# A change to a kernel

A Trainium2 kernel in raw Bass. Each change is traced through the code before it is run; then its result is given, and at the end why.

## The inputs

From the reference program:

~~~python
kernel_name = 'mk_vit_tower_cls_d2_tok_img1024_r4_776dd8'
~~~

The reference program's inputs, by name, type and shape:

~~~text
x: float32 [16, 3, 256, 256]
cls_tok: float32 [1, 1, 256]
L0_tok_learnable_weights: float32 [3]
L0_attn_Wq: float32 [256, 256]
L0_attn_Wk: float32 [256, 64]
L0_attn_Wv: float32 [256, 64]
L0_attn_Wo: float32 [256, 256]
L0_ffn_router_w: float32 [256, 4]
L0_ffn_router_b: float32 [4]
L0_ffn_w1: float32 [4, 256, 1024]
L0_ffn_w3: float32 [4, 256, 1024]
L0_ffn_w2: float32 [4, 1024, 256]
L1_attn_W_kqv: float32 [256, 768]
L1_attn_b_kqv: float32 [768]
L1_attn_W_proj: float32 [256, 256]
L1_attn_b_proj: float32 [256]
L1_attn_slopes: float32 [16]
L1_ffn_w_gate: float32 [1024, 256]
L1_ffn_w_up: float32 [1024, 256]
L1_ffn_w_down: float32 [256, 1024]
~~~

## The kernel

This version passes the check below. Parts that the changes do not touch are left out, as marked.

~~~python
import itertools
from contextlib import ExitStack
import numpy as np
import concourse.bass as bass
from concourse import mybir
ALU = mybir.AluOpType
ACT = mybir.ActivationFunctionType
AX = mybir.AxisListType
F32 = mybir.dt.float32
F16 = mybir.dt.float16
BF16 = mybir.dt.bfloat16
P = 128
B, CH, HW = 16, 3, 256
D = HW
NT = 2 * B + 1
CLS = 2 * B
# ... lines 17 to 20 left out
STEPS = B
CR = 16
# ... lines 23 to 25 left out
def run_steps(eng, step, count=STEPS):
    pairs = (count - 1) // 2
    with eng.Fori(0, pairs) as it:
        step(it * 2, 0, False)
        step(it * 2 + 1, 1, False)
    for n in range(2 * pairs, count):
        step(n, n % 2, n == count - 1)
# ... lines 33 to 35 left out
    def sb(self, name, shape, dt):
        return self.ctx.enter_context(self.nc.sbuf_tensor(f"{self.stage}_{name}", shape, dt))
    def ps(self, name, shape, dt=F32):
        return self.ctx.enter_context(self.nc.psum_tensor(f"{self.stage}_{name}", shape, dt))
    def sem(self, name):
        sem = self.ctx.enter_context(self.nc.semaphore(f"{self.stage}_{name}"))
        self.sems.append(sem)
        return sem
# ... lines 44 to 69 left out
def tokenizer(nc, H, ST, XS, x, cls_tok, learn, bands, less, cw):
    with ExitStack() as ctx:
        s = Scope(nc, ctx, "tok")
        X = s.sb("X", [P, B, CH, 2, HW], F32)
        BAND = s.sb("BAND", [P, 2, len(FILTERS), HW], F16)
        LESS = s.sb("LESS", [P, P], F16)
        CW = s.sb("CW", [P, 2, HW], F32)
        M = s.sb("M", [P, 6, 2, HW], F32)
# ... lines 78 to 83 left out
        SUMS = s.sb("SUMS", [P, 3, 6], F32)
# ... lines 85 to 103 left out
        rows_zero = s.sem("expert_rows_zeroed")
        prob = s.sem("prob_ready")
        prob16 = s.sem("prob_rounded")
        split = s.sem("prob_split")
# ... lines 108 to 135 left out
        def _(sp):
            def load(n, par):
                for c in range(CH):
                    sp.dma_start(X[:, n, c], x_v[n, :, c]).then_inc(x_in[par], 16)
            load(0, 0)
            sp.dma_start(BAND[:], bands).then_inc(const_in, 16)
            sp.dma_start(LESS[:], less).then_inc(const_in, 16)
            sp.dma_start(CW[:], cw).then_inc(const_in, 16)
            load(1, 1)
            sp.dma_start(CLSROW[:], cls_tok[0].broadcast_to([B, D])).then_inc(small_in, 16)
            sp.dma_start(LW[:], learn.rearrange("(a c) -> a c", a=1).broadcast_to([P, CH])).then_inc(small_in, 16)
            with sp.Fori(1, B // 2) as it:
                for par in range(2):
# ... lines 149 to 157 stand in the diff
            for half in (MH, ML):
                pool.memset(half[:, :, :, 0:PAD], 0.0).then_inc(pads, 1)
                pool.memset(half[:, :, :, PAD + HW:WP], 0.0).then_inc(pads, 1)
            pool.memset(ONES[:], 1.0).then_inc(pads, 1)
            pool.memset(ZERO[:], 0.0).then_inc(pads, 1)
            def halves(n, par, first):
                for c in range(CH):
                    k, j = n * 3 + c, 3 * par + c
                    pool.wait_ge(prob, k + 1)
                    if not first:
                        pool.wait_ge(e_full, CR + k - 5)
                    pool.tensor_copy(MH[:, j, :, PAD:PAD + HW], M[:, j]).then_inc(prob16, 1)
                    pool.wait_ge(prob16, k + 1)
                    pool.tensor_tensor(ML[:, j, :, PAD:PAD + HW], M[:, j], MH[:, j, :, PAD:PAD + HW], ALU.subtract).then_inc(split, 1)
# ... lines 172 to 177 left out
        def _(act):
            act.sem_inc(edge, CR)
            act.sem_inc(sq, CR)
            act.sem_inc(v_hi, CR)
            def sigmoids(n, par):
                act.wait_ge(x_in[par], (n - par) * (8 * CH) + 16 * CH)
                for c in range(CH):
                    k, j = n * 3 + c, 3 * par + c
                    act.wait_ge(split, CR + k - 5)
                    nc.scalar.activation(M[:, j], X[:, n, c], ACT.Sigmoid).then_inc(prob, 1)
            def high(k, j):
                q = j % 2
                act.wait_ge(b_full, k + 1)
                act.wait_ge(e_full, CR + k - 1)
                nc.scalar.activation(VH[:, q], PB[:, :, HW:512], ACT.Copy).then_inc(v_hi, 1)
            def squares(k, j):
                q = j % 2
                act.wait_ge(a_full, k + 1)
                act.wait_ge(edge, CR + k - 1)
                nc.scalar.activation(G2[:, q], PA[q][:].rearrange("p w (f h) -> p w f h", f=2), ACT.Square).then_inc(sq, 1)
            def root(k, j):
                q = j % 2
                act.wait_ge(e2, k + 1)
                nc.scalar.activation(G2[:, q, :, 1], G2[:, q, :, 0], ACT.Sqrt, accum_out=SUMS[:, 0, j:j + 1]).then_inc(edge, 1)
            sigmoids(0, 0)
            high(0, 0)
            def scale_first(n):
                act.wait_ge(weights, n + 1)
                nc.scalar.activation(H[:, bass.ds(n * 2, 2), :], X[:, n, 0], ACT.Copy, scale=WT[:, n, 0:1]).then_inc(first_in, 1)
            def step(n, par, first, last):
                for c in range(CH):
# ... lines 209 to 212 left out
                    if c == 0:
                        act.wait_ge(comb, CR + n - 1)
# ... lines 215 to 219 left out
                if first:
                    act.wait_ge(learn_step, 1)
                    nc.scalar.activation(LE[:], LW[:], ACT.Exp, bias=LS[:, 0:1], accum_out=LS[:, 1:2]).then_inc(exps, 1)
# ... lines 223 to 395 left out
class Stats:
    def __init__(self, s, ST):
        self.ST = ST
        self.MEAN = s.sb("MEAN", [P, NT], F32)
# ... lines 400 to 402 left out
        self.RSTD = s.sb("RSTD", [P, NT], F32)
        self.stat = s.sem("stat_step")
        self.std = s.sem("std_ready")
    def vector(self, nc, dve):
        ST, MEAN, DIFF, VAR, stat = self.ST, self.MEAN, self.DIFF, self.VAR, self.stat
# ... lines 408 to 422 left out
GT = 3
GRPS = NT // GT
GC = GT * P
WS = 64.0
NH, HD = 16, 16
NPAIR = NH // 2
NGRP = NH // 4
VW = 2 * HD
KEY = HW
# ... lines 432 to 439 left out
class Banks:
    def __init__(self, s, place, order):
        self.R = s.ps("BANKS", [P, 6, 512])
        self.place = {use: tuple(int(b) for b in banks) for banks, uses in place.items() for use in uses.split()}
# ... lines 444 to 468 left out
    def at(self, use):
# ... lines 470 to 474 left out
def image_steps(step, first=None):
# ... lines 476 to 481 left out
def attention(nc, stage, H, ST, w, wo, sel_q, sel_k, ident, blockdiag, stack_q, stack_k, rope=None, alibi=None, chosen=None):
    causal = alibi is not None
    NKV = 16 if causal else 4
    KP = NPAIR if causal else NKV
    KR = P if causal else NKV * HD
    KC = NKV * HD // KR
# ... lines 488 to 492 left out
    NV = NKV * HD
# ... lines 494 to 497 left out
    with ExitStack() as ctx:
# ... lines 499 to 511 left out
        ROWQ, ROWK = s.sb("ROWQ", [P, KEY], F32), s.sb("ROWK", [P, KEY], F32)
# ... lines 513 to 520 left out
        R = s.sb("R", [P, 2, KEY], F32)
        RH, RL = s.sb("RH", [P, 2, KEY], F16), s.sb("RL", [P, 2, KEY], F16)
        RK = s.sb("RK", [KR, KC, KEY], F32)
# ... lines 524 to 530 left out
        QSC = s.sb("QSC", [P, NPAIR, B], F16)
        KSC = s.sb("KSC", [P, KP, B], F16)
        QBA = s.sb("QBA", [P, B, 4 * NH], F16)
# ... lines 534 to 547 left out
        PT = s.sb("PT", [P, 4, 2, 2 * KEY], F32)
        PC = s.sb("PC", [P, 2, KEY], F32)
        PQ = s.sb("PQ", [NH, 2, KEY + 1], F32)
        NB = s.sb("NB", [NH, 2, 4], F32)
        PQT = s.sb("PQT", [P, 2, NH], F32)
        OM = s.sb("OM", [NH, 2, NH, HD], F32)
        RD = s.sb("RD", [P, 2, NH], F32)
# ... lines 555 to 558 left out
        NMR = s.sb("NMR", [P, NT], F32)
        firsts_ = [(RAW[:], w.rearrange("(k p) f -> p k f", p=P)), (ROWQ[:], stack_q), (ROWK[:], stack_k)]
        consts = [(SELK[:], sel_k), (MBD[:], blockdiag), (RAWO[:], wo.rearrange("(k p) f -> p k f", p=P))]
        if causal:
# ... lines 563 to 568 left out
            BCOL = s.sb("BCOL", [P, 3, 2], F32)
# ... lines 570 to 575 left out
            YG = s.sb("YG", [P, 2, 2, 2, D], F32)
# ... lines 577 to 580 left out
        else:
            TRIG = s.sb("TRIG", [P, 2, 2, KEY], F32)
# ... lines 583 to 589 left out
        st = Stats(s, ST)
# ... lines 591 to 637 left out
        rl = s.sem("r_low")
# ... lines 639 to 676 left out
        slots.read = {"TX": (xe, 1, 1), "PROJ": (r if causal else rot, 1, 1), "KP": (rk if causal else tk, 1, 1), "VP": (v1, 1, 1), "CLS": (nb if causal else pq, 1, 1),
                      "MAX": (mt, 1, 1), "STC": (pc, 1, 1), "SUMS": (on, 2, 2), "PQT": (pqt, 1, 1), "OQ": (om, 3, 1),
                      "OT": (otl if causal else occ, 1, 1), "Y": (added, 1, 1)}
# ... lines 680 to 825 left out
            def first(n):
                if causal and n == -3:
                    expert_rows(1)
                if n == -2:
                    clear_keys()
# ... lines 831 to 938 left out
            def first(n):
                if n == (-3 if causal else -2):
                    weights_high()
                if n == -2:
                    cls_normal_keep()
                if n == -1:
                    cls_high()
# ... lines 946 to 1004 left out
        def _(pe):
# ... lines 1006 to 1017 left out
            def select(out, pairs):
                for i, (sel, hl) in enumerate(pairs):
                    mm = nc.tensor.matmul(out, sel, hl, start=(i == 0), stop=(i == len(pairs) - 1), skip_group_check=True)
                return mm
# ... lines 1022 to 1326 left out
            def first(n):
                if n == -2:
                    cls_turn()
                    cls_products()
                if n == -1:
                    cls_stacks()
# ... lines 1333 to 1337 left out
        def _(dve):
# ... lines 1339 to 1343 left out
            def add_experts(m):
                dve.wait_ge(yg[1 if m < 0 else m % 2], 32 if m < 0 else 64 * (m // 2 + 1) + 32 * (m % 2))
                for i, rows, buf, t in row_tiles(m):
                    ins = nc.vector.scalar_tensor_tensor(out=H[0:rows, i, :], in0=YG[0:rows, buf, t, 0, :], scalar=GAB[0:rows, 0, i:i + 1], in1=H[0:rows, i, :],
# ... lines 1348 to 1353 left out
            def row_statistics(m):
                c = slice(CLS, NT) if m < 0 else slice(2 * m, 2 * m + 2)
                dve.wait_ge(both_rows, 1 if m < 0 else 2 * m + 3)
                for i, rows, buf, t in row_tiles(m):
                    ins = nc.vector.bn_stats(ST[:, i, :], H[:, i, :])
# ... lines 1359 to 1383 left out
            def bias_rows():
                steps = [0]
                def link(ins):
                    steps[0] += 1
                    ins.then_inc(bias_step, 1)
                    dve.wait_ge(bias_step, steps[0])
# ... lines 1390 to 1415 left out
            def cls_stacks():
# ... lines 1417 to 1434 left out
                for par in range(2):
                    rows = slice(64 * par, 64 * par + 64)
                    keys = KSC[rows].rearrange("p q b -> p b q")
                    for j in range(NPAIR // KP):
                        nc.vector.tensor_copy(KBC[rows, :, :, par].rearrange("p b (q j) -> p b q j", q=KP)[:, :, :, j], keys)
                        for copy in (0, 64):
                            ins = nc.vector.tensor_scalar(flat[rows, :, par + copy + 130 * j::130 * NPAIR // KP], keys, ROWK[rows, 0:1], None, ALU.add)
                    if not causal:
                        for j in range(2):
                            ins = nc.vector.tensor_copy(QBA[rows, :, 2 * j + par::20], QSC[rows].rearrange("p (i j) b -> p j b i", j=2)[:, j])
                ins.then_inc(blk, 1)
            def rotate(m):
                dve.wait_ge(proj, m + 1)
                slot = slots.at("PROJ")
                if causal:
                    after(dve, rl, m)
                    for c in range(2):
                        ins = nc.vector.tensor_scalar(R[:, c], slot[:, 0, c * KEY:(c + 1) * KEY], 1.0 / WS, BCOL[:, 1, c:c + 1], ALU.mult, ALU.add)
# ... lines 1453 to 1456 left out
                for c in range(2):
                    ins = nc.vector.tensor_tensor(T2[:, c], slot[:, 0, (1 - c) * KEY:(2 - c) * KEY], TRIG[:, 1, c], ALU.mult)
                ins.then_inc(rot, 1)
            def rotate_keys(m):
                dve.wait_ge(kp_, m + 1)
                slot = slots.at("KP")
                if causal:
                    after(dve, rkl, m)
                    for c in range(2):
                        ins = nc.vector.tensor_scalar(RK[:, c], slot[:, 0, c * KEY:(c + 1) * KEY], 1.0 / WS, BCOL[:, 0, c:c + 1], ALU.mult, ALU.add)
# ... lines 1467 to 1470 left out
            def values(m, par):
# ... lines 1472 to 1477 left out
                for c in range(2):
                    ins = nc.vector.scalar_tensor_tensor(out=V1[:, par, c, :, 0:HD], in0=slot[:, 0, c * NV:(c + 1) * NV].rearrange("p (g d) -> p g d", d=HD), scalar=1.0 / WS,
# ... lines 1480 to 1492 left out
            def score_max(m, u):
# ... lines 1494 to 1499 left out
                if causal and c == 0:
                    first, src = 4 * g, slot[:].rearrange("p a (h t) -> p a h t", t=P)
                else:
                    first, src = 2 * g, slot[:].rearrange("p a (h t) -> p a h t", t=KEY)
# ... lines 1504 to 1566 left out
            def first(n):
                if n == -3:
                    nc.vector.memset(ZK[:], 0.0).then_inc(zk, 1)
                    if causal:
                        bias_rows()
                        experts_in(-1)
                        experts_in(0)
                        row_scales(-1)
                        row_scales(0)
                    dve.wait_ge(f_in, NFIRST)
                    query_rows(0)
                    key_rows(0)
                    dve.wait_ge(whigh, 1)
                    nc.vector.scalar_tensor_tensor(out=WL[:], in0=RAW[:], scalar=WS, in1=WH[:], op0=ALU.mult, op1=ALU.subtract).then_inc(wlow, 1)
                if n == -2:
                    query_rows(1)
                    key_rows(1)
                    cls_columns()
                if n == -1:
                    query_rows(2)
                    key_rows(2)
                    dve.wait_ge(whigh, 2)
                    nc.vector.scalar_tensor_tensor(out=WOL[:], in0=RAWO[:], scalar=WS, in1=WOH[:], op0=ALU.mult, op1=ALU.subtract).then_inc(wlow, 1)
                    cls_stacks()
# ... lines 1591 to 1651 left out
            image_steps(step, first)
            if not causal:
                dve.wait_ge(occ, B)
            dve.sem_inc(och, 1)
            dve.wait_ge(och, 2)
            nc.vector.tensor_tensor(OCL[:], OC[:], OCH[:], ALU.subtract).then_inc(och, 1)
            dve.wait_ge(yf, B + 1)
            nc.vector.scalar_tensor_tensor(out=H[0:B, CLS, :], in0=PO[0:B, 0, 0:D], scalar=1.0 / WS, in1=H[0:B, CLS, :], op0=ALU.mult, op1=ALU.add).then_inc(added, 1)
            dve.wait_ge(added, B + 1)
            nc.vector.bn_stats(ST[:, CLS, :], H[:, CLS, :])
E4, F = 4, 1024
# ... lines 1663 to 1670 stand in the diff
        for j in range(2):
            step(j, j)
        with eng.Fori(0, (NBLK - 4) // 2) as it:
            step(it * 2 + 2, 0)
            step(it * 2 + 3, 1)
        for j in range(NBLK - 2, NBLK):
            step(j, j % 2)
    return run
def experts(nc, H, ST, XS, YS, SLOTI, GAB, ident, router_w, router_b, w1, w3, w2, moe_sq, moe_rows):
    with ExitStack() as ctx:
# ... lines 1681 to 1683 left out
        W1H, W1L, W3H, W3L, W2H, W2L = (s.sb(n, [P, E4 * 2048], F16) for n in ("W1H", "W1L", "W3H", "W3L", "W2H", "W2L"))
        XN = s.sb("XN", [P, NT, D], F32)
        flat = XN[:].rearrange("p n d -> p (n d)")
# ... lines 1687 to 1691 left out
        XTL = flat[:, 6656:7168].bitcast(F16).rearrange("p (a k t) -> p a k t", a=2, k=2)
        XTF = s.sb("XTF", [P, 2, 2, GC], F32)
        XG = s.sb("XG", [P, 2, 2, D], F32)
# ... lines 1695 to 1724 stand in the diff
        raw_in = [s.sem("raw_in0"), s.sem("raw_in1")]
        wh = s.sem("weights_high")
        wl = s.sem("weights_low")
        norm = s.sem("norm_ready")
        turned = s.sem("turned")
# ... lines 1730 to 1738 stand in the diff
        xt = s.sem("x_turned")
        xh = s.sem("x_high")
        xl = s.sem("x_low")
# ... lines 1742 to 1749 left out
        ys = [s.sem("y_out0"), s.sem("y_out1")]
        NM = 3 * E4
# ... lines 1752 to 1757 left out
            return w2[e].rearrange("(k p) f -> p k f", p=P)
        def halves(m):
            e, kind = m // 3, m % 3
# ... lines 1761 to 1766 stand in the diff
            sp.dma_start(RW[:], router_w.rearrange("(k p) e -> p k e", p=P)).then_inc(c_in, 16)
            sp.dma_start(RB[:], router_b.rearrange("(a e) -> a e", a=1).broadcast_to([P, E4])).then_inc(c_in, 16)
            sp.dma_start(SQF[:], moe_sq).then_inc(c_in, 16)
            sp.dma_start(RC[:], moe_rows).then_inc(c_in, 16)
            for m in range(NM):
# ... lines 1772 to 1780 stand in the diff
            load(0, 0)
            load(1, 1)
            def step(j, par):
                if not isinstance(j, int) or j + 2 < NBLK:
                    sp.wait_ge(xt, j + 1)
                    load(j + 2, par)
                if not isinstance(j, int) or j >= 1:
                    store(j - 1, 1 - par)
            block_steps(step)(sp)
            store(NBLK - 1, (NBLK - 1) % 2)
            sp.wait_ge(ys[0], 16 * (NBLK // 2))
# ... lines 1792 to 1803 stand in the diff
            st.scalar(nc, act)
            def keep(n, par, last):
# ... lines 1806 to 1817 stand in the diff
            def silu(j, fp):
                act.wait_ge(h1, j * 4 + fp + 1)
                if not isinstance(j, int) or j * 4 + fp >= 2:
                    act.wait_ge(prod, j * 4 + fp - 1)
                nc.scalar.activation(SG[:, fp % 2], P13[:, fp % 2], ACT.Silu, scale=1.0 / WS).then_inc(sg, 1)
# ... lines 1823 to 1827 left out
            def y_copy(j, par):
                act.wait_ge(yf, j + 1)
                if not isinstance(j, int) or j >= 2:
                    act.wait_ge(ys[par], (j - par) * 8)
                nc.scalar.activation(YB[:, par], PY[par][:], ACT.Copy).then_inc(yc, 1)
# ... lines 1833 to 1849 left out
        def _(pe):
            pe.wait_ge(c_in, 16 * 5)
            def logits(n, par, last):
                pe.wait_ge(norm, n + 1)
                pe.wait_ge(xtf, CR + n - 1)
                for t in range(GT):
                    for k in range(2):
                        mm = nc.tensor.transpose(P13[:, 2 * par + k, t * P:(t + 1) * P], XN[:, n * GT + t, k * P:(k + 1) * P], ID[:])
                mm.then_inc(turned, 1)
                pe.wait_ge(xtf, CR + n + 1)
# ... lines 1860 to 1876 stand in the diff
                pe.wait_ge(xg[par], (j - par) * 8 + 16)
                if not isinstance(j, int) or j >= 1:
                    pe.wait_ge(xl, j)
                for c in range(2):
                    for k in range(2):
# ... lines 1882 to 1888 stand in the diff
                    if not isinstance(j, int) or u >= 2:
                        pe.wait_ge(used, u - 1)
                    for i in range(2):
                        n = 0
                        for k in range(2):
                            at = bass.ds(e * 2048 + (k * F + (2 * fp + i) * P), P)
                            for W, X in ((WH, XTH), (WH, XTL), (WL, XTH)):
                                mm = nc.tensor.matmul(P13[:, b0 + fp % 2, i * BS:(i + 1) * BS], W[:, at], X[:, par, k], start=(n == 0), stop=(n == 5), skip_group_check=True)
                                n += 1
                    mm.then_inc(done, 1)
            def down(j, par, t, e):
# ... lines 1900 to 1904 left out
                for f in range(FC):
                    at = bass.ds(e * 2048 + f * D, D)
# ... lines 1907 to 1929 left out
            e = expert(NBLK - 1)
            for t in range(2):
                down(NBLK - 1, (NBLK - 1) % 2, t, e)
# ... lines 1933 to 2014 stand in the diff
            def product(j, fp):
                dve.wait_ge(sg, j * 4 + fp + 1)
                dve.wait_ge(h3, j * 4 + fp + 1)
                if not isinstance(j, int) or j * 4 + fp >= 2:
                    dve.wait_ge(gl, j * 4 + fp - 1)
                nc.vector.scalar_tensor_tensor(out=GF[:, fp % 2], in0=P13[:, 2 + fp % 2], scalar=1.0 / WS, in1=SG[:, fp % 2], op0=ALU.mult, op1=ALU.mult).then_inc(prod, 1)
            def low(j, par, fp):
                dve.wait_ge(gh, j * 4 + fp + 1)
                nc.vector.tensor_tensor(GL[:, par, 2 * fp:2 * fp + 2], GF[:, fp % 2].rearrange("p (f t) -> p f t", f=2), GH[:, par, 2 * fp:2 * fp + 2], ALU.subtract).then_inc(gl, 1)
# ... lines 2024 to 2036 left out
def bit_ffn(nc, H, ST, wg, wu, wd, ident, out):
    with ExitStack() as ctx:
# ... lines 2039 to 2048 left out
        XA = s.sb("XA", [P, NT, D], F32)
        XM = s.sb("XM", [P, NT], F32)
        XS = s.sb("XS", [P, NT], F32)
        XG = s.sb("XG", [P, 2, NT], F32)
# ... lines 2053 to 2066 left out
        PT = s.ps("PT", [P, FC, P], BF16)
        PY = s.ps("PY", [P, 512])
        PM = s.ps("PM", [P, 512])
        st = Stats(s, ST)
# ... lines 2071 to 2108 left out
        def _(sp):
# ... lines 2110 to 2112 left out
            for t in range(NT):
# ... lines 2114 to 2116 left out
                else:
                    first = 1 + (t % 2) * P
# ... lines 2119 to 2236 left out
        def _(dve):
            st.vector(nc, dve)
            for i in range(NT):
                ins = nc.vector.tensor_scalar(XA[:, i], H[:, i, :], st.MEAN[:, i:i + 1], st.RSTD[:, i:i + 1], ALU.subtract, ALU.mult)
                if i == 2 or i == NT - 1:
                    ins.then_inc(xa, 1)
            def x_scales(g):
                t = XPARTS[g]
                dve.wait_ge(xa, 1 if g == 0 else 2)
                nc.vector.tensor_reduce(XM[:, t], XA[:, t], AX.X, ALU.max, apply_absolute_value=True).then_inc(q1, 1)
# ... lines 2247 to 2249 left out
                nc.vector.reciprocal(XS[:, t], XW[:, t]).then_inc(q1, 1)
                for m in range(2):
                    nc.vector.tensor_scalar(XG[:, m, t], XW[:, t], WMEAN[:, m:m + 1], None, ALU.mult).then_inc(q1, 1)
            def weight_levels(m):
                dve.wait_ge(wr, m + 1)
                nc.vector.tensor_scalar(RAW[:, m], RAW[:, m], MAGIC, 1.0, ALU.subtract, ALU.min).then_inc(wq, 1)
# ... lines 2256 to 2260 left out
            nc.vector.reciprocal(WINV[:, 0:3], WMEAN[:, 0:3]).then_inc(wscale, 1)
# ... lines 2262 to 2264 left out
            def product(t):
# ... lines 2266 to 2272 left out
                nc.vector.tensor_reduce(Q2[:, par, 0:1], U[:, par], AX.X, ALU.max, apply_absolute_value=True).then_inc(q2, 1)
# ... lines 2274 to 2276 left out
                nc.vector.reciprocal(Q2[:, par, 2:3], Q2[:, par, 1:2]).then_inc(q2, 1)
                nc.vector.tensor_scalar(WORTH[:, t:t + 1], Q2[:, par, 1:2], WMEAN[:, 2:3], None, ALU.mult).then_inc(q2, 1)
            def add(t):
                dve.wait_ge(q2, 4 * t + 4)
                dve.wait_ge(yf, t + 1)
                nc.vector.scalar_tensor_tensor(out=H[:, t, :], in0=PY[:, 0:D], scalar=WORTH[:, t:t + 1], in1=H[:, t, :], op0=ALU.mult, op1=ALU.add).then_inc(yd, 1)
# ... lines 2283 to 2293 left out
def vit_tower(nc, x, cls_tok, learn, bands, less, cw, w_at0, wo_at0, sel_q, sel_k0, sel_k1, blockdiag, stack_q0, stack_q1, stack_k, trig_q, trig_k,
              w_at1, b_at1, b_cols, wo_at1, bo_at1, slopes, positions, masks, ident, router_w, router_b, w1, w3, w2, wg, wu, wd, moe_sq, moe_rows, out):
    with ExitStack() as ctx:
# ... lines 2297 to 2303 stand in the diff
        attention(nc, "at0", H, ST, w_at0, wo_at0, sel_q, sel_k0, ident, blockdiag, stack_q0, stack_k, rope=(trig_q, trig_k))
        experts(nc, H, ST, XS, YS, SLOTI, GAB, ident, router_w, router_b, w1, w3, w2, moe_sq, moe_rows)
        attention(nc, "at1", H, ST, w_at1, wo_at1, sel_q, sel_k1, ident, blockdiag, stack_q1, stack_k,
                  alibi=(slopes, positions, b_at1, b_cols, bo_at1, masks), chosen=(YS, SLOTI, GAB))
        bit_ffn(nc, H, ST, wg, wu, wd, ident, out)
def band(taps):
    full, reach = np.zeros((HW, HW), np.float32), len(taps) // 2
# ... lines 2311 to 2316 left out
    a, par, d, i = np.meshgrid(np.arange(2), np.arange(2), np.arange(HD), np.arange(4), indexing="ij")
    return ((2 * (2 * i + a) + par) * HD + d).reshape(-1)
def rope_order():
    c, par, d, p = np.meshgrid(np.arange(2), np.arange(2), np.arange(HD // 2), np.arange(NPAIR), indexing="ij")
# ... lines 2321 to 2323 left out
def shape_constants():
# ... lines 2325 to 2330 left out
    def select(rows_in, high, low):
        m = np.zeros((rows_in, 2, 4, P), np.float16)
        for i in range(4):
            for par in range(2):
                for d in range(HD):
                    src = d * 4 + i if rows_in < P else par * 64 + d * 4 + i
                    for blk in high:
                        m[src, 0, i, 64 * par + blk * HD + d] = 1
                    for blk in low:
                        m[src, 1, i, 64 * par + blk * HD + d] = 1
        return m
    c["sel_q"] = np.zeros((P, 2, 2, NPAIR, P), np.float16)
    for half, par, d, p in itertools.product(range(2), range(2), range(HD // 2), range(NPAIR)):
# ... lines 2344 to 2354 left out
    def tables(feature):
        sign = np.where(feature % 2 == 0, -1.0, 1.0)[..., None]
        a = ang[feature // 2].astype(np.float64)
        return np.stack([np.cos(a), sign * np.sin(a)]).astype(np.float32) / np.float32(WS)
    c["trig_q"] = tables(rope_order().reshape(2, P)).transpose(2, 0, 1, 3).copy()
    c["trig_k"] = tables(np.repeat(pair_rows(), 4)).transpose(1, 0, 2).copy()
    c["positions"] = np.tile(4.0 * (np.append(np.arange(1, KEY + 1), 0) - 128), (P, 1)).astype(np.float32)
    c["stack_q0"], c["stack_q1"], c["stack_k"] = (np.zeros((P, KEY), np.float32) for _ in range(3))
    for par in range(2):
        c["stack_q1"][64 * par + 48:64 * par + 50] = 1
        c["stack_k"][64 * par + 50:64 * par + 52] = [[-a] for a in MS]
# ... lines 2366 to 2372 stand in the diff
          "router_b": "L0_ffn_router_b", "w1": "L0_ffn_w1", "w3": "L0_ffn_w3", "w2": "L0_ffn_w2", "wo_at0": "L0_attn_Wo",
          "w_at1": "L1_attn_W_kqv", "b_at1": "L1_attn_b_kqv", "wo_at1": "L1_attn_W_proj", "bo_at1": "L1_attn_b_proj"}
_TURNED = {"wg": "L1_ffn_w_gate", "wu": "L1_ffn_w_up", "wd": "L1_ffn_w_down"}
def kernel(**inputs):
# ... lines 2377 to 2379 left out
    given = {k: np.ascontiguousarray(inputs[v]) for k, v in _NAMES.items()}
    given.update({k: np.ascontiguousarray(np.asarray(inputs[v]).T) for k, v in _TURNED.items()})
    wq, wk, wv = (np.asarray(inputs[f"L0_attn_W{n}"]) for n in "qkv")
    pairs = lambda a: a.reshape(a.shape[0], -1, 2)[:, :, ::-1].reshape(a.shape)
# ... lines 2384 to 2397 left out
~~~

## The check

Each version is built for the chip and then run in the instruction-level simulator with its race detector on. The run must end, and the outputs must be finite and agree with the reference within bounds. A version can fail by a data race, a semaphore race, a deadlock, NaN or inf, wrong values, a read of memory that it has not written, or a refusal by the build. The simulator fills memory that was never written with NaN and refuses most reads of bytes that still belong to an earlier tile. The race detector takes semaphore waits and drains, with what follows from them, as order. Queue order serves between TensorE's matmuls and transposes, except in the row-tile case below; on another engine it does not order a compute instruction's write after an earlier compute instruction's read, whatever the distance. It also counts as data races, when nothing orders them, two engines on one PSUM bank and 32-partition quadrant, reads included; two matmuls from different row tiles of one tiling mode into one bank and quadrant; and two Pool instructions in which different Q7 cores both read or both write the same 16 partitions, the cores being counted from each operand's start partition. A wait on an engine's compute instruction covers its earlier compute instructions. Most reads of SBUF or PSUM bytes last written under another tensor's name are refused, padding included.

## Change 1, to the kernel above

~~~diff
--- before.py
+++ after.py
@@ -149,9 +149,9 @@
                     sp.wait_ge(x_in[par], it * 16 * CH)
                     load(it * 2 + par, par)
             sp.wait_ge(pads, 6)
-            with sp.Fori(0, NBLK) as j:
+            with sp.Fori(0, ROWS // BS) as j:
                 sp.dma_start(XS[bass.ds(j * BS, BS), :].rearrange("(c p) d -> p c d", p=P), ZERO[:]).then_inc(rows_zero, 16)
-            sp.wait_ge(rows_zero, 16 * NBLK)
+            sp.wait_ge(rows_zero, 16 * (ROWS // BS))
         @block.gpsimd
         def _(pool):
             pool.sem_inc(split, CR)
@@ -1663,8 +1663,8 @@
 FC = F // P
 BS = 2 * P
 NBLK = 36
-ROWS = NBLK * BS
-BIG = 1.0e6
+REG = 17 * BS
+ROWS = E4 * REG
 MAGIC = 12582912.0
 def block_steps(step):
     def run(eng):
@@ -1695,30 +1695,40 @@
         YB = s.sb("YB", [P, 2, 2 * D], F32)
         SQF = s.sb("SQF", [P, 2, P], F32)
         SQ = s.sb("SQ", [P, 2, P], F16)
-        RC = s.sb("RC", [P, NBLK + NT], F32)
+        RC = s.sb("RC", [P, NBLK + NT + 5 * E4], F32)
         RW = s.sb("RW", [P, 2, E4], F32)
         RB = s.sb("RB", [P, E4], F32)
         LG = s.sb("LG", [P, NT, E4], F32)
-        PR = s.sb("PR", [P, NT, E4], F32)
+        LESS = s.sb("LESS", [P, 2, GT, E4, E4], F32)
         RK = s.sb("RK", [P, NT, E4], F32)
-        GE = s.sb("GE", [P, NT], F32)
+        M = s.sb("M", [P, NT, E4], F16)
+        SEL = s.sb("SEL", [P, 2, NT, E4], F32)
+        PICK = s.sb("PICK", [P, 2, GT, E4], F32)
+        SLOT = s.sb("SLOT", [P, 2, NT], F32)
+        SLOTX = s.sb("SLOTX", [P, 2, NT], mybir.dt.int32)
+        BACK = s.sb("BACK", [P, E4], F32)
+        LESSY = s.sb("LESSY", [P, 2, NT], F32)
+        PICKY = s.sb("PICKY", [P, 2, NT, E4], F32)
+        EREG = s.sb("EREG", [P, E4], F16)
+        GD = s.sb("GD", [P, NT, E4], F32)
+        DD = s.sb("DD", [P, NT], F32)
+        EX = s.sb("EX", [P, NT], F32)
         RD = s.sb("RD", [P, NT], F32)
-        GATE = s.sb("GATE", [P, NT, E4], F32)
-        M = s.sb("M", [P, NT, E4], F32)
-        SUMS = s.sb("SUMS", [P, 2, 32 + NT, E4], F32)
-        TOT16 = s.sb("TOT16", [P, E4], F16)
-        CNT = s.sb("CNT", [P, 2, E4], F32)
+        NB = s.sb("NB", [P, E4], F32)
+        STEP = s.sb("STEP", [P, E4], F32)
         CUM = s.sb("CUM", [P, E4], F32)
-        NB = s.sb("NB", [P, E4], F32)
-        BASE = s.sb("BASE", [P, E4], F32)
-        OFF = s.sb("OFF", [P, NBLK], F32)
-        TAB = s.sb("TAB", [P, NBLK], mybir.dt.int32)
-        SLOT = s.sb("SLOT", [P, 2, NT], F32)
+        OFF = s.sb("OFF", [P, 2, NBLK], F32)
+        HOP = s.sb("HOP", [P, NBLK], F32)
+        TAB = s.sb("TAB", [P, 2, NBLK], mybir.dt.int32)
         JJ, VALID = RC[:, 0:NBLK], RC[:, NBLK:NBLK + NT]
+        TIE = RC[:, NBLK + NT:NBLK + NT + E4 * E4].rearrange("p (n j i) -> p n j i", n=1, j=E4).broadcast_to([P, GT, E4, E4])
+        REGION = RC[:, NBLK + NT + E4 * E4:]
         P13 = s.ps("P13", [P, 4, 512])
         PT = s.ps("PT", [P, 2, BS])
         PY = [s.ps(f"PY{k}", [P, 2 * D]) for k in range(2)]
         PR_ = s.ps("PL", [P, 512])
+        R = PY[0][:, 0:NT * E4].rearrange("p (n e) -> p n e", e=E4)
+        RL = (PT[:, 0], PR_)
         st = Stats(s, ST)
         c_in = s.sem("const_in")
         sq16 = s.sem("sq_rounded")
@@ -1730,9 +1740,12 @@
         xtf = s.sem("turned_kept")
         rl = s.sem("router_logits")
         rex = s.sem("router_exp")
-        gated = s.sem("gate_step")
+        step_done = s.sem("choice_step")
+        chosen = s.sem("experts_chosen")
         ranked = s.sem("ranks_summed")
+        counted = s.sem("slots_counted")
         slots = s.sem("slots_ready")
+        apart = s.sem("logits_apart")
         table = s.sem("table_ready")
         scattered = s.sem("rows_scattered")
         xg = [s.sem("x_in0"), s.sem("x_in1")]
@@ -1761,6 +1774,8 @@
             return [a[:, e * 2048:(e + 1) * 2048] for a in ((W1H, W1L), (W3H, W3L), (W2H, W2L))[kind]]
         def rows(of, at):
             return of[bass.ds(at, BS), :].rearrange("(c p) d -> p c d", p=P)
+        def tiles(g):
+            return slice(g * GT, (g + 1) * GT)
         @block.sync
         def _(sp):
             sp.dma_start(ID[:], ident).then_inc(c_in, 16)
@@ -1772,9 +1787,12 @@
                 if m >= 2:
                     sp.wait_ge(wl, m - 1)
                 sp.dma_start(RAW[:, m % 2].rearrange("p (k f) -> p k f", k=FC if m % 3 == 2 else 2), source(m)).then_inc(raw_in[m % 2], 16)
+            sp.wait_ge(table, 1)
             sp.wait_ge(scattered, 16 * NSCAT)
+            def first(j):
+                return sp.value_load(TAB[0:1, 1, bass.ds(j, 1)], min_val=0, max_val=ROWS - BS)
             def load(j, par):
-                sp.dma_start(XG[:, par], rows(XS, j * BS)).then_inc(xg[par], 16)
+                sp.dma_start(XG[:, par], rows(XS, first(j))).then_inc(xg[par], 16)
             def store(j, par):
                 sp.wait_ge(yc, j + 1)
                 sp.dma_start(rows(YS, j * BS), YB[:, par].rearrange("p (c d) -> p c d", c=2)).then_inc(ys[par], 16)
@@ -1792,12 +1810,13 @@
             sp.wait_ge(ys[1], 16 * (NBLK // 2))
         @block.gpsimd
         def _(pool):
-            pool.wait_ge(slots, 1)
-            pool.wait_ge(norm, GRPS)
             for i in range(NT):
+                if i % GT == 0:
+                    pool.wait_ge(norm, i // GT + 1)
+                    pool.wait_ge(slots, i // GT + 1)
                 n = B if i == CLS else P
                 for a in range(2):
-                    pool.indirect_dma_start(out=XS[:, :], out_offset=bass.IndirectOffsetOnAxis(ap=SLOTI[0:n, a, i:i + 1], axis=0),
+                    pool.indirect_dma_start(out=XS[:, :], out_offset=bass.IndirectOffsetOnAxis(ap=SLOTX[0:n, a, i:i + 1], axis=0),
                                             in_=XN[0:n, i, :], in_offset=None).then_inc(scattered, 16)
         @block.scalar
         def _(act):
@@ -1806,12 +1825,16 @@
                 act.wait_ge(turned, n + 1)
                 act.wait_ge(rl, CR + n - 1)
                 nc.scalar.activation(XTF[:, par], P13[:, 2 * par:2 * par + 2, 0:GC], ACT.Copy).then_inc(xtf, 1)
-            run_steps(act, keep, GRPS)
-            act.wait_ge(gated, 2)
-            nc.scalar.activation(PR[:], PR[:], ACT.Exp).then_inc(rex, 1)
-            for m in range(NM):
+            def high_weights(m):
                 act.wait_ge(raw_in[m % 2], 16 * (m // 2 + 1))
                 nc.scalar.activation(halves(m)[0], RAW[:, m % 2], ACT.Copy, scale=WS).then_inc(wh, 1)
+            ahead = {3: (0,), 4: (1,), 5: (2,), 6: (3,), 7: (4, 5), 8: (6,), 9: (7,), 10: range(8, NM)}
+            for g in range(GRPS):
+                keep(g, g % 2, False)
+                for m in ahead.get(g, ()):
+                    high_weights(m)
+            act.wait_ge(apart, 1)
+            nc.scalar.activation(EX[:], DD[:], ACT.Exp).then_inc(rex, 1)
             def x_high(j, par):
                 act.wait_ge(xt, j + 1)
                 nc.scalar.activation(XTH[:, par], PT[:], ACT.Copy).then_inc(xh, 1)
@@ -1860,17 +1883,29 @@
                 for t in range(GT):
                     i = n * GT + t
                     for k in range(2):
-                        mm = nc.tensor.matmul(PR_[:, bass.ds(i * E4, E4)], XTF[:, par, k, t * P:(t + 1) * P], RW[:, k], start=(k == 0), stop=(k == 1), skip_group_check=True)
+                        mm = nc.tensor.matmul(RL[par][:, t * E4:(t + 1) * E4], XTF[:, par, k, t * P:(t + 1) * P], RW[:, k], start=(k == 0), stop=(k == 1), skip_group_check=True)
                 mm.then_inc(rl, 1)
             pe.sem_inc(rl, CR)
             pe.sem_inc(xtf, CR)
-            for n in range(GRPS):
+            def rank(g):
+                a, b = g * GT, (g + 1) * GT
+                pe.wait_ge(chosen, g + 1)
+                nc.tensor.matmul(R[:, a:b], SQ[:, 0], M[:, a:b], start=True, stop=False, skip_group_check=True)
+                nc.tensor.matmul(R[:, a:b], SQ[:, 1], EREG[:].rearrange("p (n e) -> p n e", n=1).broadcast_to([P, GT, E4]), start=False, stop=(g == 0), skip_group_check=True)
+                for t in range(b - 1):
+                    at = max(a, t + 1)
+                    mm = nc.tensor.matmul(R[:, at:b], SQ[:, 1], M[:, t:t + 1].broadcast_to([P, b - at, E4]), start=False, stop=(t == b - 2), skip_group_check=True)
+                mm.then_inc(ranked, 1)
+                for t in range(a, b):
+                    mm = nc.tensor.matmul(PY[1][:, 0:E4], SQ[:, 1], M[:, t], start=(t == 0), stop=(t == NT - 1), skip_group_check=True)
+                if b == NT:
+                    mm.then_inc(counted, 1)
+            pe.wait_ge(sq16, 3)
+            logits(0, 0, False)
+            for n in range(1, GRPS):
                 logits(n, n % 2, False)
-            pe.wait_ge(ranked, 1)
-            pe.wait_ge(sq16, 1)
-            for a in range(2):
-                mm = nc.tensor.matmul(PR_[:, 256 + a * E4:256 + (a + 1) * E4], SQ[:, a], TOT16[:], start=(a == 0), stop=(a == 1), skip_group_check=True)
-            mm.then_inc(ranked, 1)
+                rank(n - 1)
+            rank(GRPS - 1)
             pe.wait_ge(wl, NM)
             pe.wait_ge(table, 1)
             def turn(j, par):
@@ -1882,7 +1917,7 @@
                         mm = nc.tensor.transpose(PT[:, k, c * P:(c + 1) * P], XG[:, par, c, k * P:(k + 1) * P], ID[:])
                 mm.then_inc(xt, 1)
             def expert(j):
-                return pe.value_load(TAB[0:1, bass.ds(j, 1)], min_val=0, max_val=E4 - 1)
+                return pe.value_load(TAB[0:1, 0, bass.ds(j, 1)], min_val=0, max_val=E4 - 1)
             def up(j, par, fp, e):
                 u = j * 4 + fp
                 for b0, WH, WL, done, used in ((0, W1H, W1L, h1, sg), (2, W3H, W3L, h3, prod)):
@@ -1933,82 +1968,98 @@
         @block.vector
         def _(dve):
             st.vector(nc, dve)
-            with dve.Fori(0, GRPS) as m:
-                for t in range(GT):
-                    i = m * GT + t
-                    ins = nc.vector.tensor_scalar(XN[:, i], H[:, i, :], st.MEAN[:, bass.ds(i, 1)], st.RSTD[:, bass.ds(i, 1)], ALU.subtract, ALU.mult)
+            def normalise(g):
+                for i in range(g * GT, (g + 1) * GT):
+                    ins = nc.vector.tensor_scalar(XN[:, i], H[:, i, :], st.MEAN[:, i:i + 1], st.RSTD[:, i:i + 1], ALU.subtract, ALU.mult)
                 ins.then_inc(norm, 1)
+            normalise(0)
             dve.wait_ge(c_in, 16 * 5)
-            nc.vector.memset(SUMS[:, :, 0:32], 0.0).then_inc(sq16, 1)
             nc.vector.tensor_copy(SQ[:], SQF[:]).then_inc(sq16, 1)
-            dve.wait_ge(rl, CR + GRPS)
+            nc.vector.tensor_copy(EREG[:], REGION).then_inc(sq16, 1)
+            nc.vector.memset(OFF[:, 0], 0.0).then_inc(sq16, 1)
+            normalise(1)
             count = [0]
             def link(ins):
                 count[0] += 1
-                ins.then_inc(gated, 1)
-                dve.wait_ge(gated, count[0])
-            def over(a):
-                return a[:].rearrange("p (n e) -> p n e", e=1).broadcast_to([P, NT, E4])
+                ins.then_inc(step_done, 1)
+                dve.wait_ge(step_done, count[0])
             def each(a):
-                return a.rearrange("p (n e) -> p n e", n=1).broadcast_to([P, NT, E4])
-            logits = PR_[:, 0:NT * E4].rearrange("p (n e) -> p n e", e=E4)
-            nc.vector.tensor_tensor(LG[:], logits, each(RB[:]), ALU.add).then_inc(rl, 1)
-            dve.wait_ge(rl, CR + GRPS + 1)
-            link(nc.vector.tensor_reduce(GE[:], LG[:], AX.X, ALU.max))
-            nc.vector.tensor_tensor(PR[:], LG[:], over(GE), ALU.subtract).then_inc(gated, 1)
-            count[0] += 1
-            dve.wait_ge(rex, 1)
-            link(nc.vector.tensor_reduce(GE[:], PR[:], AX.X, ALU.add))
-            link(nc.vector.reciprocal(RD[:], GE[:]))
-            link(nc.vector.tensor_tensor(PR[:], PR[:], over(RD), ALU.mult))
-            link(nc.vector.memset(RK[:], 0.0))
-            for i in range(E4):
-                for j in range(i + 1, E4):
-                    link(nc.vector.tensor_tensor(GE[:], PR[:, :, i], PR[:, :, j], ALU.is_ge))
-                    link(nc.vector.tensor_tensor(RK[:, :, j], RK[:, :, j], GE[:], ALU.add))
-                    link(nc.vector.scalar_tensor_tensor(out=RK[:, :, i], in0=RK[:, :, i], scalar=1.0, in1=GE[:], op0=ALU.add, op1=ALU.subtract))
-            nc.vector.scalar_tensor_tensor(out=PR[:], in0=RK[:], scalar=1.5, in1=PR[:], op0=ALU.is_lt, op1=ALU.mult).then_inc(gated, 1)
-            count[0] += 1
-            link(nc.vector.scalar_tensor_tensor(out=M[:], in0=RK[:], scalar=1.5, in1=over(VALID), op0=ALU.is_lt, op1=ALU.mult))
-            nc.vector.tensor_copy(SUMS[:, 0, 32:], M[:]).then_inc(gated, 1)
-            nc.vector.tensor_reduce(GE[:], PR[:], AX.X, ALU.add).then_inc(gated, 1)
-            count[0] += 2
-            dve.wait_ge(gated, count[0])
-            for k, d in enumerate((1, 2, 4, 8, 16, 32)):
-                link(nc.vector.tensor_tensor(SUMS[:, (k + 1) % 2, 32:], SUMS[:, k % 2, 32:], SUMS[:, k % 2, 32 - d:32 + NT - d], ALU.add))
-            nc.vector.tensor_copy(TOT16[:], SUMS[:, 0, 32 + NT - 1]).then_inc(ranked, 1)
-            link(nc.vector.reciprocal(RD[:], GE[:]))
-            link(nc.vector.tensor_scalar(RD[:], RD[:], 1.0 / WS, None, ALU.mult))
-            link(nc.vector.tensor_tensor(GATE[:], PR[:], over(RD), ALU.mult))
-            dve.wait_ge(ranked, 2)
-            link(nc.vector.tensor_copy(CNT[:], PR_[:, 256:256 + 2 * E4].rearrange("p (a e) -> p a e", a=2)))
-            link(nc.vector.tensor_scalar(NB[:], CNT[:, 1], 1.0 / BS, 127.5 / BS, ALU.mult, ALU.add))
-            link(nc.vector.tensor_scalar(NB[:], NB[:], MAGIC, None, ALU.add))
-            link(nc.vector.tensor_scalar(NB[:], NB[:], MAGIC, None, ALU.subtract))
-            link(nc.vector.tensor_copy(CUM[:], NB[:]))
-            for e in range(1, E4):
-                link(nc.vector.tensor_tensor(CUM[:, e:e + 1], CUM[:, e:e + 1], CUM[:, e - 1:e], ALU.add))
-            link(nc.vector.tensor_tensor(BASE[:], CUM[:], NB[:], ALU.subtract))
-            link(nc.vector.scalar_tensor_tensor(out=BASE[:], in0=BASE[:], scalar=float(BS), in1=CNT[:, 0], op0=ALU.mult, op1=ALU.add))
-            link(nc.vector.tensor_tensor(SUMS[:, 1, 32:], SUMS[:, 0, 32:], M[:], ALU.subtract))
-            link(nc.vector.tensor_tensor(SUMS[:, 0, 32:], SUMS[:, 1, 32:], each(BASE[:]), ALU.add))
-            for a, sign, pick in ((0, -BIG, ALU.min), (1, BIG, ALU.max)):
-                link(nc.vector.scalar_tensor_tensor(out=SUMS[:, 1, 32:], in0=M[:], scalar=sign, in1=SUMS[:, 0, 32:], op0=ALU.mult, op1=ALU.add))
-                link(nc.vector.tensor_reduce(SLOT[:, a], SUMS[:, 1, 32:], AX.X, pick))
-                link(nc.vector.tensor_scalar(SLOTI[:, a], SLOT[:, a], -sign, None, ALU.add))
-                link(nc.vector.tensor_tensor(PR[:], SUMS[:, 1, 32:], SLOT[:, a].rearrange("p (n e) -> p n e", e=1).broadcast_to([P, NT, E4]), ALU.is_equal))
-                link(nc.vector.tensor_tensor(PR[:], PR[:], GATE[:], ALU.mult))
-                link(nc.vector.tensor_reduce(GAB[:, a], PR[:], AX.X, ALU.add))
-            dve.sem_inc(slots, 1)
-            link(nc.vector.memset(OFF[:], 0.0))
-            for e in range(E4 - 1):
-                link(nc.vector.scalar_tensor_tensor(out=OFF[:], in0=JJ, scalar=CUM[:, e:e + 1], in1=OFF[:], op0=ALU.is_ge, op1=ALU.add))
-            link(nc.vector.tensor_copy(TAB[:], OFF[:]))
-            dve.sem_inc(table, 1)
-            for m in range(NM):
+                return a.rearrange("p (n e) -> p n e", n=1).broadcast_to([P, GT, E4])
+            def choose(g):
+                now = tiles(g)
+                lg = LG[:, now]
+                dve.wait_ge(rl, CR + g + 1)
+                link(nc.vector.tensor_tensor(lg, RL[g % 2][:, 0:GT * E4].rearrange("p (n e) -> p n e", e=E4), each(RB[:]), ALU.add))
+                link(nc.vector.tensor_tensor(LESS[:, 0], lg.rearrange("p n (j i) -> p n j i", j=1).broadcast_to([P, GT, E4, E4]),
+                                             lg.rearrange("p n (j i) -> p n j i", i=1).broadcast_to([P, GT, E4, E4]), ALU.subtract))
+                link(nc.vector.tensor_tensor(LESS[:, 1], LESS[:, 0], TIE, ALU.is_ge))
+                link(nc.vector.tensor_reduce(RK[:, now], LESS[:, 1], AX.X, ALU.add))
+                nc.vector.scalar_tensor_tensor(out=M[:, now], in0=RK[:, now], scalar=1.5, in1=VALID[:, now].rearrange("p (n e) -> p n e", e=1).broadcast_to([P, GT, E4]), op0=ALU.is_lt, op1=ALU.mult).then_inc(chosen, 1)
+                for a in range(2):
+                    nc.vector.tensor_scalar(SEL[:, a, now], RK[:, now], float(a), None, ALU.is_equal).then_inc(step_done, 1)
+                count[0] += 2
+            def place(g):
+                now = tiles(g)
+                dve.wait_ge(step_done, count[0])
+                dve.wait_ge(ranked, g + 1)
+                for a in range(2):
+                    nc.vector.tensor_tensor(PICK[:, a], R[:, now], SEL[:, a, now], ALU.mult).then_inc(step_done, 1)
+                count[0] += 2
+                dve.wait_ge(step_done, count[0])
+                link(nc.vector.tensor_reduce(SLOT[:, :, now], PICK[:], AX.X, ALU.add))
+                nc.vector.tensor_copy(SLOTX[:, :, now], SLOT[:, :, now]).then_inc(slots, 1)
+            def split(m):
                 hi, lo = halves(m)
                 dve.wait_ge(wh, m + 1)
                 nc.vector.scalar_tensor_tensor(out=lo, in0=RAW[:, m % 2], scalar=WS, in1=hi, op0=ALU.mult, op1=ALU.subtract).then_inc(wl, 1)
+            splits = {1: (0,), 2: (1,), 3: (2,), 4: (3,), 5: (4, 5), 6: (6,), 7: (7,), 8: (8,), 9: (9, 10)}
+            for g in range(GRPS):
+                choose(g)
+                if g + 2 < GRPS:
+                    normalise(g + 2)
+                place(g)
+                for m in splits.get(g, ()):
+                    split(m)
+            dve.wait_ge(counted, 1)
+            link(nc.vector.tensor_scalar(NB[:], PY[1][:, 0:E4], 1.0 / BS, 127.5 / BS, ALU.mult, ALU.add))
+            link(nc.vector.tensor_scalar(NB[:], NB[:], MAGIC, None, ALU.add))
+            link(nc.vector.tensor_scalar(NB[:], NB[:], MAGIC, None, ALU.subtract))
+            nc.vector.tensor_copy(CUM[:], NB[:]).then_inc(step_done, 1)
+            nc.vector.tensor_scalar(STEP[:], NB[:], -float(BS), float(REG), ALU.mult, ALU.add).then_inc(step_done, 1)
+            nc.vector.tensor_scalar(OFF[:, 1], JJ, float(BS), None, ALU.mult).then_inc(step_done, 1)
+            count[0] += 3
+            dve.wait_ge(step_done, count[0])
+            for e in range(1, E4 - 1):
+                link(nc.vector.tensor_tensor(CUM[:, e:e + 1], CUM[:, e:e + 1], CUM[:, e - 1:e], ALU.add))
+            for e in range(E4 - 1):
+                nc.vector.tensor_scalar(HOP[:], JJ, CUM[:, e:e + 1], STEP[:, e:e + 1], ALU.is_ge, ALU.mult).then_inc(step_done, 1)
+                nc.vector.scalar_tensor_tensor(out=OFF[:, 0], in0=JJ, scalar=CUM[:, e:e + 1], in1=OFF[:, 0], op0=ALU.is_ge, op1=ALU.add).then_inc(step_done, 1)
+                count[0] += 2
+                dve.wait_ge(step_done, count[0])
+                link(nc.vector.tensor_tensor(OFF[:, 1], OFF[:, 1], HOP[:], ALU.add))
+            link(nc.vector.tensor_scalar(OFF[:, 1], OFF[:, 1], float(ROWS - BS), None, ALU.min))
+            nc.vector.tensor_copy(TAB[:], OFF[:]).then_inc(table, 1)
+            nc.vector.memset(BACK[:, 0:1], 0.0).then_inc(step_done, 1)
+            count[0] += 1
+            link(nc.vector.tensor_copy(BACK[:, 1:2], STEP[:, 0:1]))
+            for e in range(2, E4):
+                link(nc.vector.tensor_tensor(BACK[:, e:e + 1], BACK[:, e - 1:e], STEP[:, e - 1:e], ALU.add))
+            for a in range(2):
+                nc.vector.tensor_tensor(PICKY[:, a], SEL[:, a], BACK[:].rearrange("p (n e) -> p n e", n=1).broadcast_to([P, NT, E4]), ALU.mult).then_inc(step_done, 1)
+            count[0] += 2
+            dve.wait_ge(step_done, count[0])
+            link(nc.vector.tensor_reduce(LESSY[:], PICKY[:], AX.X, ALU.add))
+            nc.vector.tensor_tensor(SLOTI[:], SLOT[:], LESSY[:], ALU.subtract)
+            link(nc.vector.tensor_tensor(GD[:], SEL[:, 1], SEL[:, 0], ALU.subtract))
+            link(nc.vector.tensor_tensor(GD[:], GD[:], LG[:], ALU.mult))
+            nc.vector.tensor_reduce(DD[:], GD[:], AX.X, ALU.add).then_inc(apart, 1)
+            split(NM - 1)
+            dve.wait_ge(rex, 1)
+            link(nc.vector.tensor_scalar(RD[:], EX[:], 1.0, None, ALU.add))
+            link(nc.vector.reciprocal(RD[:], RD[:]))
+            link(nc.vector.tensor_scalar(RD[:], RD[:], 1.0 / WS, None, ALU.mult))
+            nc.vector.tensor_copy(GAB[:, 0], RD[:])
+            nc.vector.tensor_tensor(GAB[:, 1], RD[:], EX[:], ALU.mult)
             def x_low(j, par):
                 dve.wait_ge(xh, j + 1)
                 nc.vector.tensor_tensor(XTL[:, par], PT[:], XTH[:, par], ALU.subtract).then_inc(xl, 1)
@@ -2297,7 +2348,7 @@
         H = ctx.enter_context(nc.sbuf_tensor("H", [P, NT, D], F32))
         ST = ctx.enter_context(nc.sbuf_tensor("ST", [P, NT, 6], F32))
         XS = nc.dram_tensor("moe_xs", (ROWS, D), F32).ap()
-        YS = nc.dram_tensor("moe_ys", (ROWS, D), F32).ap()
+        YS = nc.dram_tensor("moe_ys", (NBLK * BS, D), F32).ap()
         SLOTI = ctx.enter_context(nc.sbuf_tensor("SLOTI", [P, 2, NT], mybir.dt.int32))
         GAB = ctx.enter_context(nc.sbuf_tensor("GAB", [P, 2, NT], F32))
         tokenizer(nc, H, ST, XS, x, cls_tok, learn, bands, less, cw)
@@ -2366,7 +2417,10 @@
     q, k = np.arange(P)[:, None], np.arange(P)[None, :]
     c["moe_sq"] = np.stack([np.triu(np.ones((P, P)), 1), np.ones((P, P))], 1).astype(np.float32)
     valid = (np.arange(NT)[None, :] < CLS) | (np.arange(P)[:, None] < B)
-    c["moe_rows"] = np.concatenate([np.tile(np.arange(NBLK), (P, 1)), valid], 1).astype(np.float32)
+    e = np.arange(E4)
+    tie = np.select([e[None, :] < e[:, None], e[None, :] > e[:, None]], [0.0, 1.2e-38], 3e38)
+    every = lambda a: np.tile(a.reshape(1, -1), (P, 1))
+    c["moe_rows"] = np.concatenate([every(np.arange(NBLK)), valid, every(tie), every(e * (REG // P))], 1).astype(np.float32)
     c["masks"] = np.stack([np.where(k > q, -1e30, 0), np.where(q > k, -1e30, 0)], 1).astype(np.float32)
     return c
 _NAMES = {"x": "x", "cls_tok": "cls_tok", "learn": "L0_tok_learnable_weights", "router_w": "L0_ffn_router_w",
~~~

### Trace

1. Hunks in order.
 - Tokenizer: the zeroing loop of `XS` and its wait go from `NBLK` (36) to `ROWS // BS`.
 - Constants: `REG = 17 * BS` = 4352, `ROWS = E4 * REG` = 17408; `BIG` goes.
 - Buffers: `RC` widens; `LESS`, `SEL`, `PICK`, `SLOTX`, `BACK`, `STEP`, `HOP` and others are new; `M` becomes F16; `OFF` and `TAB` gain a plane. PSUM views: `R` in `PY[0]`, `RL = (PT[:, 0], PR_)`.
 - Semaphores: `step_done`, `chosen`, `counted`, `apart` replace `gated`.
 - SP: waits for `table`, loads `XS` at a value from `TAB[0:1, 1, ...]`.
 - Pool: scatters per group through `SLOTX`.
 - ACT: weight halves interleaved with `keep`; `Exp` on `DD`.
 - PE: logits into two banks, `rank(g)`.
 - DVE: routing rewritten per group.
 - Host: `YS` has `NBLK * BS` rows; `moe_rows` gains `tie` and region columns.

2. Zeroing and sizes. 17408/256 = 68 trips, wait 16*68 = 1088, matching `rows_zero` increments. Tokens number 32*128+16 = 4112, so one expert's region of 4352 holds every token. `RC` width is 36+33+20 = 89; the host makes 36+33+16+4 = 89. `E4` is defined at module level. SBUF: removed names free about 4.1 KB, new ones take about 5.0 KB per partition; growth is under 1 KiB and the total cannot be formed from the printed lines.

3. PSUM. `P13` four banks, `PT` 2*256*4 = 2 KiB one bank, `PY` two, `PL` one: eight, unchanged. `R` uses 132 columns of `PY[0]`; the counts use four columns of `PY[1]`.

4. Can `logits(n)` overwrite `RL[n%2]` before `choose(n-2)` has read it? PE order is logits(1), rank(0), logits(2), rank(1), and so on. logits(2) follows rank(0), whose `pe.wait_ge(chosen, 1)` is met by the `M` write of choose(0), issued after the linked read of `RL[0]`. For n=10, rank(8) waits `chosen` 9. The other parity is another bank, so DVE reading one while PE writes the other is no collision.

5. Does rank(g+1) write `PY[0]` while place(g) reads it? rank(g+1) waits `chosen` g+2, set in choose(g+1), which DVE issues after place(g) has waited for both `PICK` products. Ordered. `PY[1]` is read only after `counted`; PE's next use is `down`, behind `pe.wait_ge(table, 1)`.

6. Accumulation in rank(g). The first matmul has `start=True` on columns a:b; the PSUM page of the Trainium skill says this clears the bank's bits, not data. Earlier groups' columns keep their finished values and are read no more, and every later matmul of this group finds its bits set and adds. For g=0: a triangle term, `EREG`, then t=0 onto 1:3 and t=1 onto 2:3; the early `stop` for g=0 does nothing on silicon per the same page. For g=10: t=0..29 onto 30:33, 30 onto 31:33, 31 onto 32:33. `EREG` holds e*34, exact in F16, and 128 partitions sum to e*4352 = e*REG. The count group in `PY[1]` starts at t=0 and stops at t=32 with no other start in that bank. Operands are F16 on both sides.

7. `P13` and `XTF`: logits(n) waits `xtf` CR+n-1, so keep(n-2) is done; keep(n) waits `rl` CR+n-1, so logits(n-2) is done. The removed DVE increment of `rl` had a matching removed wait.

8. Choice arithmetic. `LESS[:, 0][n,j,i]` = lg[i]-lg[j]. `tie` gives 0 for i<j (ties win), 1.2e-38 for i>j (strict), 3e38 on the diagonal (never). So `RK[j]` counts the experts that beat j. The row-major flattening agrees with `"p (n j i)"`. Three free dims suffice for each operand.

9. Does the interleaving deadlock? high(m) needs load m, which needs `wl` m-1; split(m) needs `wh` m+1.
 - g=1: split(0) needs high(0) after keep(3); logits(3) needs `norm` 4, emitted by normalise(3) just before place(1), and rank(1) needs `chosen` 2, already given. Runs.
 - g=5: split(4), split(5) need keep(7), `norm` 8 (just emitted), and `wl` 3 and 4, from split(2), split(3) at g=3, 4. Runs.
 - g=8: split(8) needs keep(10), `norm` 11 emitted, `wl` 7 from split(6). Runs.
 - g=9: split(9) and split(10) need `wl` 8 and 9, given at g=7 and 8. high(11) needs `wl` 10, from split(9).
 - place(g) needs logits(g+1), hence keep(g+1) after `ahead[g]`: ahead[7] needs `wl` 4, ahead[9] needs 6; both earlier.
 ACT then waits `apart`, given before split(11); DVE waits `rex` after it. No cycle. RAW slots stay guarded by the `wl` wait before each load.

10. DVE hazards between unlinked neighbours. `SEL` writes are covered by the wait at the head of place. `PICK` and `LESS` are rewritten only after a linked reader. `HOP` is rewritten after the linked `OFF[:, 1]` add. The early `OFF[:, 0]` memset precedes many awaited DVE instructions, which cover it. `BACK[:, 0:1]` is counted, and the next link waits for it. `SLOT` is linked before `SLOTX`. Final `SLOTI` and `GAB` writes carry no increment; later DVE increments (`xl`, `prod`) cover them, so PE and the store chain follow. The stage boundary is left out.

11. Table. Ceiling: (1+127.5)/256 rounds to 1, (256+127.5)/256 to 1, zero to 0. For block j of expert e, `OFF[:, 1]` = j*BS plus the sum of REG-NB*BS over earlier experts = e*REG plus the local block. Unused tail blocks are clamped to 17152, equal to the load's `max_val`, and those rows were zeroed. 8224 picks need at most 36 blocks. `SLOTI` subtracts the same `BACK`, giving compact `YS` rows; all 36 blocks are stored.

12. Gates: `DD` = second minus first logit, `EX` = exp, weights 1/(1+EX) and EX/(1+EX), scaled by 1/WS. Column 0 is the first choice in both `SLOTI` and `GAB`.

13. Could SP read `TAB` or `XS` early? `sp.wait_ge(table, 1)` and the wait for all scatters stand before `load(0, 0)`. The scatter waits `norm` and `slots` of its own group. `XTL`, which aliases `XN`, is written only behind loads that follow all scatters. `value_load` on SP has the form already used on PE; whether a SP register limit bites is not visible.

14. Weighing: no fault found. The riskiest new access is PE rewriting `RL` and `PY[0]` while DVE reads them, closed by `pe.wait_ge(chosen, g + 1)`. Remaining doubt is in left-out lines: the SBUF total, the stage boundary, and any hidden use of removed names. The forecast is a pass.

Verdict before the run: it passes the check (chance of passing: 84 in 100).

### Result

The version passed the check. It also gave the right result on a Trainium2 chip.

## Why change 1 passed

A near version deadlocked:

~~~text
DeadlockException: Deadlock detected!
simulate(): machine quiescent with 42 timeline(s) still parked — deadlock:
  core 0 I-12897: parked on SemWait { wait: SyncWait { sync_type: semaphore, id: 221, ant_name: Some("moe_weights_low"), wait_mode: sem_ge_imm, wait_value: Some(1), wait_reg: None }, receive_overhead_ns: 0 }
  core 0 I-13182: parked on SemWait { wait: SyncWait { sync_type: semaphore, id: 231, ant_name: Some("moe_slots_ready"), wait_mode: sem_ge_imm, wait_value: Some(3), wait_reg: None }, receive_overhead_ns: 8 }
[cut]
~~~

From that version to this one (the hunks that bear on the fault; 6 others are left out):

~~~diff
--- before.py
+++ after.py
@@ -1822,9 +1826,12 @@
                 act.wait_ge(rl, CR + n - 1)
                 nc.scalar.activation(XTF[:, par], P13[:, 2 * par:2 * par + 2, 0:GC], ACT.Copy).then_inc(xtf, 1)
+            def high_weights(m):
+                act.wait_ge(raw_in[m % 2], 16 * (m // 2 + 1))
+                nc.scalar.activation(halves(m)[0], RAW[:, m % 2], ACT.Copy, scale=WS).then_inc(wh, 1)
+            ahead = {3: (0,), 4: (1,), 5: (2,), 6: (3,), 7: (4, 5), 8: (6,), 9: (7,), 10: range(8, NM)}
             for g in range(GRPS):
                 keep(g, g % 2, False)
-            for m in range(NM):
-                act.wait_ge(raw_in[m % 2], 16 * (m // 2 + 1))
-                nc.scalar.activation(halves(m)[0], RAW[:, m % 2], ACT.Copy, scale=WS).then_inc(wh, 1)
+                for m in ahead.get(g, ()):
+                    high_weights(m)
             act.wait_ge(apart, 1)
             nc.scalar.activation(EX[:], DD[:], ACT.Exp).then_inc(rex, 1)
~~~

It most easily breaks in the interleaving of ACT with the routing. DVE runs split(0) right after place(1), and split(0) waits `wh` 1. PE runs logits(3) and then rank(2), which waits `chosen` 3, and choose(2) follows split(0) on DVE. So keep(3) is the last `keep` that ACT can finish before split(0). `ahead = {3: (0,), ...}` puts high_weights(0) directly after it, and the later entries keep step with `splits`: {4: 1} for g=2, {7: (4, 5)} for g=5.

The near version ran all eleven `keep` calls before any weight half. ACT then waits at keep(4) for `turned` 5, PE at rank(2) for `chosen` 3, and DVE at split(0) for `wh` 1: a cycle. The message fits. One timeline waits `moe_weights_low` 1, likely SP before loading m=2 (`sp.wait_ge(wl, m - 1)`). Another waits `moe_slots_ready` 3, likely Pool at i=6, because place(2) never ran. The three engines of the cycle are not among the printed lines. The deciding rule comes from the code: each engine issues in program order and these waits close a loop. The version passed in the simulator and gave the right result on the chip.

The trace in hindsight. Step 9 decided it: it ran the `ahead` and `splits` tables against `norm`, `chosen` and `wl`, and its counts hold on recounting. Step 11 is false in "Unused tail blocks are clamped to 17152". Such blocks continue through expert 3's region from 3 * 4352 = 13056, and the minimum acts only above 17152. With eight blocks for expert 3, the first unused one starts at 15104. The conclusion stands, since the 68 zeroing trips cover all 17408 rows. Step 14 named the `RL` and `PY[0]` rewrites as riskiest; the near run points to the ACT order instead. Steps 2, 10 and 13 left the SBUF total, the stage boundary and the SP registers to unseen lines; the pass settles them for this build.

To carry over. When work for one engine is interleaved into another engine's loop, find for each new wait the last producer trip that can still run before the waiter blocks, and check that the producing instruction is issued by then.
